# A change to a kernel

A Trainium2 kernel in raw Bass. Each change is traced through the code before it is run; then its result is given, and at the end why.

## The inputs

From the reference program:

~~~python
kernel_name = 'mk_xattn_ffn_d1_seqx_r4_3fc444'
~~~

The reference program's inputs, by name, type and shape:

~~~text
x: float32 [128, 128, 256]
ctx_1024: float32 [128, 128, 256]
L0_xattn_Wq: float32 [256, 256]
L0_xattn_Wk: float32 [256, 256]
L0_xattn_Wv: float32 [256, 256]
L0_xattn_lambda_q1: float32 [8]
L0_xattn_lambda_q2: float32 [8]
L0_xattn_lambda_k1: float32 [8]
L0_xattn_lambda_k2: float32 [8]
L0_ffn_gate_w: float32 [16, 256]
L0_ffn_w_gate: float32 [16, 256, 128]
L0_ffn_w_up: float32 [16, 256, 128]
L0_ffn_w_down: float32 [16, 128, 256]
L0_ffn_ws_gate: float32 [256, 128]
L0_ffn_ws_up: float32 [256, 128]
L0_ffn_ws_down: float32 [128, 256]
~~~

## The kernel

This version passes the check below. Parts that the changes do not touch are left out, as marked.

~~~python
from contextlib import ExitStack
import concourse.bass as bass
from concourse import mybir
ALU = mybir.AluOpType
ACT = mybir.ActivationFunctionType
AX = mybir.AxisListType
F32 = mybir.dt.float32
BF16 = mybir.dt.bfloat16
F32R = mybir.dt.float32r
U32 = mybir.dt.uint32
I32 = mybir.dt.int32
P = 128
HEADS = 16
SUB = 2 * HEADS
PARTS = 3
ROWS = 48
# ... lines 17 to 29 stand in the diff
    def plus(self, n):
        return Step(self.k, self.off + n, self.unroll)
    def idx(self):
        return self.off if self.k is None else self.k * self.unroll + self.off
    def par(self):
        return self.off % 2
    def pair(self):
        return Step(self.k, self.off // 2, self.unroll // 2)
    def is_in(self, lo, hi):
        return self.k is not None or lo <= self.off < hi
def program(nc, x, ctxT, lq1, lk1, lq2, lk2, wqT, wkT, wvT, gate_wT, w_gu, w_dn, ws_gu, ws_dn, out):
    NB, _, D = x.shape
    NS = NB // 2
    T = NB * P
    NT = TOPK * T // P + gate_wT.shape[-1]
    E = gate_wT.shape[-1]
    CAP = T
    DK = D // P
    SHH = SUB // 2
    DH = D // HEADS
# ... lines 50 to 57 stand in the diff
    x2_g = x2_dram.rearrange("(g u) p d -> g p u d", u=2)
    stack_dram = nc.dram_tensor("stack_dram", (2, 2, 2, ROWS, SHH, SW), BF16, kind="Internal").ap()
    max_dram = nc.dram_tensor("max_dram", (2, 2, 2, 2, SHH, P), BF16, kind="Internal").ap()
    N_ROWS = E * CAP
    rows_dram = nc.dram_tensor("rows_dram", (N_ROWS, D), F32, kind="Internal").ap()
    tags_dram = nc.dram_tensor("tags_dram", (N_ROWS, 2), F32, kind="Internal").ap()
    routed_dram = nc.dram_tensor("routed_dram", (T * TOPK, D), F32, kind="Internal").ap()
    routed_g = routed_dram.rearrange("(g u p k) d -> g p u (k d)", u=2, p=P, k=TOPK)
    out_g = out.rearrange("(g u) p d -> g p u d", u=2)
    with ExitStack() as st:
        def sb(name, shape, dt=F32):
            return st.enter_context(nc.sbuf_tensor(name, shape, dt))
        def ps(name):
            return st.enter_context(nc.psum_tensor(name, [P, 512], F32))
        def sem(name):
            return st.enter_context(nc.semaphore(name))
        st_ps = [ps(f"st_ps{i}") for i in range(2)]
        mx_ps = [ps(f"mx_ps{i}") for i in range(2)]
        o_ps = [ps(f"o_ps{i}") for i in range(2)]
        ms_ps = [ps(f"ms_ps{i}") for i in range(2)]
        tp_ps, gu_ps, hp_ps, eo_ps = st_ps, mx_ps, o_ps, ms_ps
        with ExitStack() as first_st:
# ... lines 80 to 85 left out
            stacks = first_sb("stacks", [P, 4 * SHH * SW // 2])
            spare = first_sb("spare", [P, E * D + DK * 2 * HID + D])
            x_in = first_sb("x_in", [P, 2, D])
            c_in = first_sb("c_in", [P, DK, SW])
            x_res = [first_sb(f"x_res{i}", [P, 2, D]) for i in range(2)]
            xn = first_sb("xn", [P, 2, D])
            xnT = first_sb("xnT", [P, 2, DK, SW])
            cT = [first_sb(f"cT{i}", [P, 2, DK, SW]) for i in range(2)]
# ... lines 94 to 117 left out
        lam_p = sb("lam_p", [P, 2, HALF])
        lam_s = sb("lam_s", [P, 2])
        lam_e = sb("lam_e", [P, 2])
        coef = sb("coef", [P, SHH])
        ident = sb("ident", [P, P])
        identb = sb("identb", [P, P], BF16)
        upper = sb("upper", [P, P], BF16)
        onesb = sb("onesb", [P, P], BF16)
        iota_e = sb("iota_e", [P, E])
        neghalf = sb("neghalf", [P, 2])
        taken = [0]
        def carve(words, pattern, **sizes):
            taken[0] += words
            return spare[:, taken[0] - words:taken[0]].rearrange(pattern, **sizes)
        def carve_parts():
            taken[0] += PARTS * 256
            return spare.bitcast(BF16)[:, 2 * taken[0] - PARTS * 512:2 * taken[0]].rearrange("p (r n) -> p r n", r=PARTS)
        def stack(n):
            return stacks.bitcast(BF16)[:, n * SHH * SW:(n + 1) * SHH * SW].rearrange("p (j t) -> p j t", j=SHH)
        q_st, k_st = [stack(0), stack(1)], [stack(2), stack(3)]
        prob = [carve(512, "p n -> p n") for _ in range(4)]
# ... lines 139 to 150 stand in the diff
        h2 = [sb(f"h2_{i}", [P, 2, D]) for i in range(2)]
        h2T = sb("h2T", [P, DK, SW])
        bs1 = sb("bs1", [P, 2, 6])
        mv1 = sb("mv1", [P, 2, 2])
        ve1 = sb("ve1", [P, 2])
        bs2 = sb("bs2", [P, 2, 6])
        mv2 = sb("mv2", [P, 2, 2])
        ve2 = sb("ve2", [P, 2])
        mv_all = sb("mv_all", [P, NS, 4])
        ez = sb("ez", [P, 2 * E])
        ez1 = sb("ez1", [P, 2 * E])
        score = sb("score", [P, 2, E])
        top = sb("top", [P, 2, 8])
        topi = sb("topi", [P, 2, 8], U32)
        topf = sb("topf", [P, 2, TOPK])
# ... lines 166 to 211 left out
        d_eo = [sem(f"d_eo{i}") for i in range(4)]
        d_tok = [sem(f"d_tok{i}") for i in range(4)]
        d_got = [sem(f"d_got{i}") for i in range(4)]
        d_out = [sem(f"d_out{i}") for i in range(2)]
        v_tab, p_tab, v_row = sem("v_tab"), sem("p_tab"), sem("v_row")
        p_tp, a_tp = [sem("p_tp2"), sem("p_tp3")], [sem("a_tp2"), sem("a_tp3")]
        p_gu, a_gate = [sem("p_gu2"), sem("p_gu3")], [sem("a_gate2"), sem("a_gate3")]
        v_hid, p_hp = [sem("v_hid2"), sem("v_hid3")], [sem("p_hp2"), sem("p_hp3")]
        a_hT, p_eo = [sem("a_hT2"), sem("a_hT3")], [sem("p_eo2"), sem("p_eo3")]
        g_ones = sem("g_ones")
        a_w1, v_w1, v_xl, v_cl = sem("a_w1"), sem("v_w1"), sem("v_xl"), sem("v_cl")
        v_tl, v_hl = [sem("v_tl2"), sem("v_tl3")], [sem("v_hl2"), sem("v_hl3")]
        a_wh, v_wl = sem("a_wh"), sem("v_wl")
        v_res = [sem("v_res2"), sem("v_res3")]
        v_s3, v_h3, g_a0, g_a1, v_all = sem("v_s3"), sem("v_h3"), sem("g_a0"), sem("g_a1"), sem("v_all")
# ... lines 227 to 238 stand in the diff
        g_set, v_xn, g_qb, g_qs, g_kb, g_ks = (sem("g_set"), sem("v_xn"), sem("g_qb"), sem("g_qs"),
                                               sem("g_kb"), sem("g_ks"))
        g_att, g_x2, v_h2, g_r1, g_r2 = sem("g_att"), sem("g_x2"), sem("v_h2"), sem("g_r1"), sem("g_r2")
        passed = sem("passed")
        SETUP = 17
        N_W = 8
        PW = 2 * 3 * 16
        STK = 4 * 16
        MR = 2 * 16
        SCAT = 2 * 2 * TOPK * 16
        RT = 12
        first, lo, hi, end = -3, 4, NS - 4, NS + 2
        def wait(eng, sem, inc, s, j=0, last=None, plain=False):
            if s.k is None:
                v = inc * s.off + j
                if last is not None:
                    v = min(v, inc * last)
                if v > 0:
                    eng.wait_ge(sem, v)
            else:
                eng.wait_ge(sem, s.k * (s.unroll * inc) + (inc * s.off + j))
                if plain or eng.engine in (mybir.EngineType.SP, mybir.EngineType.Pool):
                    eng.sem_inc(passed, 1)
# ... lines 262 to 306 left out
        def _(sp):
# ... lines 308 to 313 left out
            def step(it):
                a, b, d, ln = it.plus(2), it.plus(1), it.plus(-1), it.plus(3)
                p = it.par()
                if it.k is None and it.off == 0:
                    sp.wait_ge(g_set, SETUP)
                    sp.dma_start(rows_dram.rearrange("(e n) d -> n e d", e=E)[CAP - P:CAP],
                                 zeros[:, :].unsqueeze(1).to_broadcast([P, E, D])).then_inc(d_zero, 16)
                    sp.dma_start(tags_dram.rearrange("(e n) d -> n e d", e=E)[CAP - P:CAP],
                                 no_tag[:, :].unsqueeze(1).to_broadcast([P, E, 2])).then_inc(d_zero, 16)
# ... lines 323 to 337 left out
                if a.is_in(0, NS):
                    for n, (done, buf, landed) in enumerate(((g_qs, qp, d_qw), (g_ks, kp, d_kw))):
# ... lines 340 to 342 left out
                        for h in range(2):
                            rows = stack_dram[p, n, h].rearrange("(r d) j t -> (d j) r t", d=HALF)
                            part = buf[:, :, h * SW:(h + 1) * SW]
                            for r, m in ((0, 3), (3, 2), (5, 1)):
                                if n == 0:
                                    src = part[:, 0:m, :]
                                else:
                                    src = part[:, 3 - m:4 - m, :].to_broadcast([P, m, SW])
# ... lines 351 to 359 left out
                if a.is_in(0, NS):
                    wait(sp, p_st, NCH, it, NCH)
# ... lines 362 to 376 left out
            def max_rows(s, u):
                p = s.par()
# ... lines 379 to 420 left out
                if t.is_in(0, NB):
                    sp.dma_start(got_pair[t.off // 2 % 4][:, :, :],
                                 routed_g[bass.ds(t.pair().idx(), 1)].rearrange("g p u n -> (g p) u n")
                                 ).then_inc(d_got[t.off // 2 % 4], 16)
                t = j.plus(-2)
                if t.is_in(0, NB):
                    wait(sp, v_res[1], 1, t, 2)
                    sp.dma_start(out_g[bass.ds(t.pair().idx(), 1)].rearrange("g p u d -> (g p) u d"),
                                 res_pair[t.off // 2 % 2][:, :, :]).then_inc(d_out[t.off // 2 % 2], 16)
            token_steps(sp, token_step)
            for i in range(2):
                sp.wait_ge(d_out[i], 16 * (NB // 4))
        @block.tensor
        def _(pe):
            pe.wait_ge(d_w, 16 * N_W)
# ... lines 436 to 441 stand in the diff
                return pe.matmul(out_ps, rnd(still[1]), rnd(moving[0]), start=False, stop=stop)
            def scores(s, k):
                u, c = divmod(k, NCH // 2)
                h, p = c // 4, s.par()
                if c == 0:
                    wait(pe, d_m[u], MR, s, MR)
                for i in range(CHUNK):
                    j = CHUNK * (c % 4) + i
                    mm = pe.matmul(st_ps[k % 2][:, i * P:(i + 1) * P],
                                   k_st[p][64 * h:64 * h + KROWS, j, u * P:(u + 1) * P],
# ... lines 452 to 469 stand in the diff
                if k == 0:
                    wait(pe, d_stk, STK, s, STK)
                wait(pe, v_red, NCH, s, k - 1)
                for i in range(CHUNK):
                    j = CHUNK * (c % 4) + i
                    mm = pe.matmul(mx_ps[k % 2][:, i * P:(i + 1) * P],
                                   q_st[p][64 * h:64 * h + ROWS, j, u * P:(u + 1) * P],
                                   k_st[p][64 * h:64 * h + ROWS, j, u * P:(u + 1) * P], start=True, stop=True)
                mm.then_inc(p_mx, 1)
            def turn_max(s, u, bank):
                wait(pe, v_mx, 2, s, u + 1, plain=True)
                pe.transpose(bank.bitcast(BF16)[0:2 * SUB, 0:P], mxp[:, u, :], identb[:, :]).then_inc(p_mT, 1)
            def turn(src, bank, done):
                for u in range(2):
                    for h in range(DK):
                        mm = pe.transpose(bank[:, h * SW + u * P:h * SW + (u + 1) * P], src[:, u, h * P:(h + 1) * P],
                                          ident[:, :])
                mm.then_inc(done, 1)
            def project(n, src, bank, done):
                for m in range(2):
                    for h in range(DK):
                        mm = product(bank[:, m * SW:(m + 1) * SW],
                                     [w[:, n, h, m * P:(m + 1) * P] for w in (w_hi, w_lo)],
                                     [src[:, i, h, :] for i in range(2)], h == 0, h == DK - 1)
                mm.then_inc(done, 1)
            def side(it, k):
                a, b, d, r = it.plus(2), it.plus(1), it.plus(-1), it.plus(-2)
                do_a, do_b, do_d = a.is_in(0, NS), b.is_in(0, NS), d.is_in(0, NS)
# ... lines 498 to 504 left out
                if k == 3 and do_b:
                    if do_a:
                        wait(pe, v_xl, 1, a, 1)
                    else:
                        wait(pe, a_mT, 2, it, 1, last=NS)
                    wait(pe, v_cl, 1, b, 1)
                    for u in range(2):
                        for h in range(DK):
                            mm = product(M1[:, u * SW:(u + 1) * SW],
                                         [cT[b.par()][:, i, h, u * P:(u + 1) * P] for i in range(2)],
                                         [w[:, 2, h, :] for w in (w_hi, w_lo)], h == 0, h == DK - 1)
                    mm.then_inc(p_v, 1)
                if k == 4 and do_a:
                    wait(pe, v_xl, 1, a, 1)
                    wait(pe, a_mT, 2, it, 2, last=NS)
                    project(0, xnT, M0, p_q)
                if k == 5 and do_a:
# ... lines 522 to 535 stand in the diff
                        wait(pe, v_k, 1, a, 1)
# ... lines 537 to 543 stand in the diff
                        wait(pe, a_v, 1, b, 1, last=NS)
                        wait(pe, a_mT, 2, it, 1, last=NS)
                    wait(pe, a_h, 1, d, 1)
                    for u in range(2):
                        for h in range(DK):
                            mm = pe.matmul(M1[:, u * E:(u + 1) * E], h2T[:, h, u * P:(u + 1) * P], gw_sb[:, h, :],
                                           start=(h == 0), stop=(h == DK - 1))
                    mm.then_inc(p_lg, 1)
                if k == 11 and do_b:
                    wait(pe, v_pf, 1, r, 1)
                    wait(pe, a_e, 1, d, 1, last=NS)
                    if d.k is None and d.off < 0 and do_a:
                        wait(pe, v_k, 1, a, 1)
                    turn_max(b, 0, M1)
                if do_b:
                    for n in MAX_SLOTS.get(k, ()):
                        maxima(b, n)
            def step(it):
                d = it.plus(-1)
                for k in range(NCH):
                    cur, prev = it.is_in(0, NS), k < 2 and d.is_in(0, NS)
                    if cur or prev or k >= 2:
                        if it.is_in(0, NS + (1 if k < 2 else 0)):
# ... lines 567 to 577 stand in the diff
            pe.wait_ge(v_pf, NS)
            pe.transpose(M0[0:E, 0:P], count[:, :], ident[:, :]).then_inc(p_tab, 1)
            pe.wait_ge(v_tab, 10)
            pe.matmul(M1[0:E, 0:1], upto[:, :], tiles_n[:, :], start=True, stop=True).then_inc(p_tab, 1)
            pe.wait_ge(v_tab, 13)
            pe.matmul(M0[0:1, 0:NT], one_skip[:, 0:1], past[:, :], start=True, stop=True)
            pe.matmul(M1[0:1, 0:NT], one_skip[:, 1:2], past[:, :], start=True, stop=True).then_inc(p_tab, 1)
            pe.wait_ge(a_exp, NCH * NS)
            pe.wait_ge(v_red, NCH * NS)
            pe.wait_ge(v_cb, 4 * NS)
            pe.wait_ge(v_row, 3)
            pe.wait_ge(v_wl, len(pieces))
            def ffn(ph, n, j, turned, free_in, w_up, w_down):
                up = w_up(j.plus(1)) if j.plus(1).is_in(0, n) else None
                down = w_down(j.plus(-1)) if j.plus(-1).is_in(0, n) else None
                t = j.plus(2)
                if t.is_in(0, n):
                    turned(t)
                    for h in range(DK):
                        mm = pe.transpose(tp_ps[t.off % 2][:, h * P:(h + 1) * P],
                                          free_in(t)[:, h * P:(h + 1) * P], ident[:, :])
                    mm.then_inc(p_tp[ph], 1)
                t = j.plus(1)
                if t.is_in(0, n):
                    wait(pe, v_tl[ph], 1, t, 1)
                    for h in range(DK):
                        mm = product(gu_ps[t.off % 2][:, 0:2 * HID],
                                     [rows_T[t.off % 2][:, i, h * P:(h + 1) * P] for i in range(2)],
                                     up(h), h == 0, h == DK - 1)
                    mm.then_inc(p_gu[ph], 1)
                t = j
                if t.is_in(0, n):
                    wait(pe, v_hid[ph], 1, t, 1)
                    pe.transpose(hp_ps[t.off % 2][:, 0:P], hid[t.off % 2][:, :], ident[:, :]).then_inc(p_hp[ph], 1)
# ... lines 612 to 625 left out
                e = expert_of(t)
                return lambda h: [w[:, bass.ds(e, 1), h, :].rearrange("p e n -> p (e n)") for w in (w_gu_hi, w_gu_lo)]
            def routed_down(t):
                e = expert_of(t)
                return [w[:, bass.ds(e, 1), :].rearrange("p e n -> p (e n)") for w in (w_dn_hi, w_dn_lo)]
            expert_steps(pe, lambda j: ffn(0, NT, j, lambda t: wait_par(pe, d_row, 16, t),
                                           lambda t: tok_in[t.off % 8], routed_up, routed_down))
            token_steps(pe, lambda j: ffn(1, NB, j, lambda t: wait(pe, v_h3, 1, t, 1), lambda t: h3[t.off % 2],
                                          lambda t: lambda h: (ws_gu_hi[:, h, :], ws_gu_lo[:, h, :]),
                                          lambda t: (ws_dn_hi[:, :], ws_dn_lo[:, :])))
        @block.scalar
        def _(act):
            M0, M1 = ms_ps
            act.wait_ge(d_w, 16 * N_W)
            nc.scalar.activation(rnd(w_hi[:, :, :, :].rearrange("p w k n -> p (w k n)")),
# ... lines 641 to 646 stand in the diff
                nc.scalar.activation(mxT[u][:, :], bank.bitcast(BF16)[0:2 * SUB, 0:P], ACT.Copy).then_inc(a_mT, 1)
            def step(it):
                a, b, d = it.plus(2), it.plus(1), it.plus(-1)
                do_a, do_b, do_c, do_d = a.is_in(0, NS), b.is_in(0, NS), it.is_in(0, NS), d.is_in(0, NS)
                for k in range(NCH):
                    if do_c:
                        wait(act, p_st, NCH, it, k + 1)
# ... lines 654 to 659 stand in the diff
                        wait(act, p_xT, 1, a, 1)
                        wait(act, p_q, 1, a)
                        nc.scalar.activation(rnd(xnT[:, 0, :, :]), M1[:, :], ACT.Copy).then_inc(a_x, 1)
                    if k == 2 and do_a:
                        wait(act, d_c, 16, a, 16)
                        wait(act, p_v, 1, it, 1)
                        wait(act, p_k, 1, it, 1)
                        nc.scalar.activation(rnd(cT[a.par()][:, 0, :, :]), c_in[:, :, :], ACT.Copy).then_inc(a_c, 1)
# ... lines 668 to 674 stand in the diff
                    if k == 4 and do_a:
                        wait(act, p_q, 1, a, 1)
                        wait(act, d_qw, PW, a)
                        nc.scalar.activation(qp[:, 0, :], M0[:, :], ACT.Copy).then_inc(a_q, 1)
                    if k == 5 and do_a:
# ... lines 680 to 690 stand in the diff
                    if k == 11 and do_b:
                        copy_max(b, 0, M1)
            steps(act, step)
            act.wait_ge(d_we, 16 * (2 * lo + 2))
            act.wait_ge(p_mx, NCH * NS)
            act.wait_ge(p_st, NCH * NS)
            act.wait_ge(d_stk, STK * NS)
            for i in range(2):
                act.wait_ge(d_m[i], MR * NS)
            act.wait_ge(p_pv, NCH * NS)
            act.wait_ge(g_qs, NS)
            act.wait_ge(g_ks, NS)
            act.wait_ge(d_qw, PW * NS)
            act.wait_ge(d_kw, PW * NS)
            for weights, _, high in pieces:
                nc.scalar.activation(rnd(high), weights, ACT.Copy).then_inc(a_wh, 1)
            pad_rows(act, 1)
            def ffn(ph, n, j):
                t = j.plus(2)
                if t.is_in(0, n):
                    wait(act, p_tp[ph], 1, t, 1)
                    nc.scalar.activation(rnd(rows_T[t.off % 2][:, 0, :]), tp_ps[t.off % 2][:, 0:D],
                                         ACT.Copy).then_inc(a_tp[ph], 1)
                t = j.plus(1)
                if t.is_in(0, n):
                    wait(act, p_gu[ph], 1, t, 1)
                    nc.scalar.activation(gate[t.off % 2][:, :], gu_ps[t.off % 2][:, 0:HID],
                                         ACT.Silu).then_inc(a_gate[ph], 1)
                t = j
                if t.is_in(0, n):
                    wait(act, p_hp[ph], 1, t, 1)
                    nc.scalar.activation(rnd(hid_T[t.off % 2][:, 0, :]), hp_ps[t.off % 2][:, 0:P],
                                         ACT.Copy).then_inc(a_hT[ph], 1)
            expert_steps(act, lambda j: ffn(0, NT, j))
            token_steps(act, lambda j: ffn(1, NB, j))
        @block.vector
        def _(dve):
# ... lines 728 to 745 stand in the diff
                            w_in[:, :, :].rearrange("p w n -> p (w n)"),
                            w_hi[:, :, :, :].rearrange("p w k n -> p (w k n)"), ALU.subtract).then_inc(v_w1, 1)
            def turned_low(s, whole, a_done, parts, v_done):
                wait(dve, a_done, 1, s, 1)
                v.tensor_tensor(rnd(parts[:, 1, :, :].rearrange("p h t -> p (h t)")), whole,
                                parts[:, 0, :, :].rearrange("p h t -> p (h t)"), ALU.subtract).then_inc(v_done, 1)
            def rest(s, bank, a_done, part, tmp, g_done, v_done):
                wait(dve, a_done, 1, s, 1)
                wait(dve, g_done, 1, s)
                v.tensor_tensor(tmp[:, :], bank[:, :], part[:, 0, :], ALU.subtract).then_inc(v_done, 1)
            def reduce_max(s, k):
                u, c = divmod(k, NCH // 2)
                wait(dve, p_mx, NCH, s, k + 1)
                if c == 0:
                    wait(dve, v_mxa, 2, s, u - 1)
                v.tensor_reduce(mx[:, u, c * CHUNK:(c + 1) * CHUNK],
                                mx_ps[k % 2][:, :].rearrange("p (c n) -> p c n", c=CHUNK), AX.X,
                                ALU.max).then_inc(v_red, 1)
                if c == NCH // 2 - 1:
                    wait(dve, v_red, NCH, s, k + 1)
                    wait(dve, p_mT, 2, s, u - 1)
                    v.tensor_copy(mxp[:, u, 0:SUB], mx[:, u, :]).then_inc(v_mxa, 1)
                    wait(dve, v_mxa, 2, s, u + 1)
# ... lines 769 to 776 stand in the diff
                v.tensor_tensor(rlc[:, :], rl[:, :], coef[:, :], ALU.mult).then_inc(v_rlc, 1)
                wait(dve, v_rlc, 4, s, h + 1)
                wait(dve, g_att, 4, s, h - 1)
                v.tensor_tensor(o_sc[h % 2][:, :, :], o[:, :, 0:DH],
                                rlc[:, :].unsqueeze(2).to_broadcast([P, SHH, DH]), ALU.mult).then_inc(v_cb, 1)
            def stats(s, src, st_b, mv, ve, v_b, v_s, v_done):
                wait(dve, v_done, 2, s)
                for u in range(2):
                    v.bn_stats(st_b[:, u, :], src[:, u, :]).then_inc(v_b, 1)
                for u in range(2):
                    wait(dve, v_b, 2, s, u + 1, plain=True)
                    v.bn_aggr(mv[:, u, :], st_b[:, u, :]).then_inc(v_s, 1)
                wait(dve, v_s, 3, s, 2)
                v.tensor_scalar(ve[:, :], mv[:, :, 1], EPS, None, ALU.add).then_inc(v_s, 1)
            def norm(s, src, mv, dst, g_r, v_done):
# ... lines 792 to 795 left out
            def best_two(s):
                wait(dve, a_e, 1, s, 1)
                v.tensor_scalar(ez1[:, :], ez[:, :], 1.0, None, ALU.add).then_inc(v_rt, 1)
# ... lines 799 to 806 left out
                v.tensor_tensor(den[:, :], top[:, :, 0], top[:, :, 1], ALU.add).then_inc(v_rt, 1)
            def choice(s):
                wait(dve, v_rt, RT, s, 7)
                v.tensor_copy(topf[:, :, :], topi[:, :, 0:TOPK]).then_inc(v_rt, 1)
                v.tensor_scalar(den1[:, :], den[:, :], 1e-20, None, ALU.add).then_inc(v_rt, 1)
                wait(dve, v_rt, RT, s, 9)
                v.tensor_tensor(hot[:, :, :, :].rearrange("p u k e -> p (u k) e"),
                                iota_e[:, :].unsqueeze(1).to_broadcast([P, 2 * TOPK, E]),
                                topf[:, :, :].rearrange("p u k -> p (u k)").unsqueeze(2)
                                .to_broadcast([P, 2 * TOPK, E]), ALU.is_equal).then_inc(v_rt, 1)
# ... lines 817 to 819 left out
                v.tensor_tensor(hots[:, :, :], hot[:, :, 0, :], hot[:, :, 1, :], ALU.add).then_inc(v_hot, 1)
                v.scalar_tensor_tensor(
                    tag[s.par()][:, :, 1].rearrange("p (u k) -> p u k", u=2), top[:, :, 0:TOPK],
                    ROUTE_SCALE, rden[:, :].unsqueeze(2).to_broadcast([P, 2, TOPK]), ALU.mult,
                    ALU.mult).then_inc(v_rt, 1)
            def places(s):
# ... lines 826 to 828 left out
                v.tensor_tensor(base[:, 1, :], base[:, 0, :], tot[:, 0, :], ALU.add).then_inc(v_ps, 1)
                wait(dve, v_ps, 3, s, 1)
                v.tensor_tensor(pb[:, :, :], M1[:, 2 * E:4 * E].rearrange("p (u e) -> p u e", u=2), base[:, :, :],
                                ALU.add).then_inc(v_ps, 1)
                wait(dve, v_ps, 3, s, 2)
                v.tensor_tensor(base[:, 0, :], base[:, 1, :], tot[:, 1, :], ALU.add).then_inc(v_pf, 1)
                v.tensor_tensor(hotp[:, :, :, :], hot[:, :, :, :],
                                pb[:, :, :].unsqueeze(2).to_broadcast([P, 2, TOPK, E]), ALU.mult).then_inc(v_ps, 1)
            def positions(s):
                wait(dve, v_ps, 3, s, 3)
                v.tensor_reduce(posf[:, :], hotp[:, :, :, :].rearrange("p u k e -> p (u k) e"), AX.X,
                                ALU.add).then_inc(v_w, 1)
                wait(dve, v_w, 1, s, 1)
                wait(dve, v_pf, 1, s, 1)
                wait_par(dve, d_scat, SCAT, s.plus(-2))
                v.tensor_copy(posi[s.par()][:, :], posf[:, :]).then_inc(v_pos, 1)
            def step(it):
                a, b, d, ln, r = it.plus(2), it.plus(1), it.plus(-1), it.plus(3), it.plus(-2)
                do_a, do_b, do_d, do_ln, do_r = (a.is_in(0, NS), b.is_in(0, NS), d.is_in(0, NS), ln.is_in(0, NS),
                                                 r.is_in(0, NS))
                for k in range(NCH):
                    if k == 0 and do_r:
                        best_two(r)
                    if k == 1 and do_a:
# ... lines 853 to 863 stand in the diff
                        rest(a, M0, a_q, qp, q_rest, g_qs, v_q)
                    if k == 5 and do_a:
                        rest(a, M1, a_k, kp, k_rest, g_ks, v_k)
# ... lines 867 to 890 stand in the diff
            def tab(ins):
                ins.then_inc(v_tab, 1)
                n_tab[0] += 1
                dve.wait_ge(v_tab, n_tab[0])
            dve.wait_ge(v_pf, NS)
            tab(v.tensor_tensor(count[:, :], base[:, 0, :], cap_e[:, :], ALU.subtract))
            tab(v.tensor_scalar(full[:, :], count[0:1, :], float(CAP - P), None, ALU.is_gt))
            tab(v.scalar_tensor_tensor(room[:, :], full[:, :], float(1 << 20), base[0:1, 0, :], ALU.mult, ALU.add))
            tab(v.tensor_reduce(least[:, :], room[:, :], AX.X, ALU.min))
            tab(v.scalar_tensor_tensor(room[:, :], base[0:1, 0, :], least[:, 0:1], full[:, :], ALU.subtract,
                                       ALU.mult))
            tab(v.tensor_tensor(pad_f[:, :], base[0:1, 0, :], room[:, :], ALU.subtract))
            v.tensor_copy(pad_tab[:, :], pad_f[:, :]).then_inc(v_row, 1)
            dve.wait_ge(p_tab, 1)
            tab(v.tensor_scalar(tiles_n[:, :], M0[0:E, 0:1], float(P - 1), None, ALU.add))
# ... lines 906 to 908 left out
            tab(v.tensor_scalar(one_skip[:, 1:2], tiles_n[:, :], float(-P), float(CAP), ALU.mult, ALU.add))
# ... lines 910 to 914 left out
            tab(v.scalar_tensor_tensor(row_f[:, :], iota_t[0:1, :], float(P), M1[0:1, 0:NT], ALU.mult, ALU.add))
# ... lines 916 to 953 left out
            def token_step(j):
# ... lines 955 to 970 left out
                if t.is_in(0, NB):
# ... lines 972 to 976 left out
                    v.tensor_tensor(res[t.off % 4][:, :], eo_ps[t.off % 2][:, 0:D], acc_pair[t.off // 2 % 2][:, t.off % 2, :],
                                    ALU.add).then_inc(v_res[1], 1)
            token_steps(dve, token_step)
        @block.gpsimd
        def _(gp):
            g = nc.gpsimd
            n = 0
            for ins in ([g.memset(ident[:, :], 0.0), g.memset(identb[:, :], 0.0), g.memset(upper[:, :], 1.0),
                         g.memset(onesb[:, :], 1.0), g.memset(neghalf[:, :], -0.5), g.memset(coef[:, :], 1.0),
# ... lines 986 to 990 left out
            for m in (ident, identb):
# ... lines 992 to 1008 left out
                            pattern=[[1, E]], channel_multiplier=-1).then_inc(g_set, 1)
            assert n + 7 == SETUP
            for i in range(2):
                g.memset(k_st[i][:, :, :], -1.0).then_inc(g_ones, 1)
            gp.wait_ge(g_set, SETUP)
            def deviation(s, ve, mv, v_s, g_r):
                wait(gp, v_s, 3, s, 3)
                g.tensor_tensor(mv[:, :, 1], ve[:, :], neghalf[:, :], ALU.pow).then_inc(g_r, 1)
            def split(s, tmp, part, v_done, g_b, g_done, landed):
                wait(gp, v_done, 1, s, 1)
                wait(gp, landed, PW, s)
                g.tensor_copy(part[:, 1, :], tmp[:, :]).then_inc(g_b, 1)
                wait(gp, g_b, 1, s, 1)
                g.tensor_tensor(part[:, 2, :], tmp[:, :], part[:, 1, :], ALU.subtract).then_inc(g_done, 1)
            def residual(s, h):
                u, m = divmod(h, 2)
# ... lines 1025 to 1032 stand in the diff
                    wait_par(gp, d_x2, 16, s.plus(-2))
                    wait(gp, v_h2, 2, s.plus(-1))
                g.tensor_tensor(x2[p][:, u, m * P:(m + 1) * P].rearrange("p (h d) -> p h d", d=DH), att[:, :, :],
                                x_res[p][:, u, m * P:(m + 1) * P].rearrange("p (h d) -> p h d", d=DH),
                                ALU.add).then_inc(g_x2, 1)
            def numbers(s):
                wait_par(gp, d_scat, SCAT, s.plus(-2))
                wait(gp, g_num, 1, s)
                g.tensor_copy(tag[s.par()].bitcast(U32)[:, :, 0], number[:, :]).then_inc(g_tag, 1)
                wait(gp, g_tag, 1, s, 1)
                g.tensor_scalar(number[:, :], number[:, :], float(TOPK * SW), None, ALU.add).then_inc(g_num, 1)
            def scatter(s, u):
                p = s.par()
                if s.k is None and s.off == 0:
                    gp.wait_ge(d_zero, 32)
# ... lines 1048 to 1059 left out
            def step(it):
                a, d, ln, r = it.plus(2), it.plus(-1), it.plus(3), it.plus(-2)
                do_c = it.is_in(0, NS)
# ... lines 1063 to 1068 left out
                if do_c:
# ... lines 1070 to 1072 left out
                if do_c:
# ... lines 1074 to 1078 left out
                if do_c:
# ... lines 1080 to 1092 left out
            def token_step(j):
                t = j
                if t.is_in(0, NB) and t.off % 2 == 0:
                    two = got_pair[t.off // 2 % 4]
                    wait_par(gp, d_got, 16, t.pair())
                    g.tensor_tensor(two[:, :, 0:D], two[:, :, 0:D], two[:, :, D:2 * D], ALU.add).then_inc(g_a0, 2)
# ... lines 1099 to 1101 left out
                    g.tensor_tensor(acc_pair[t.off // 2 % 2][:, :, :], two[:, :, 0:D],
                                    tok_pair[t.off // 2 % 4][:, :, :], ALU.add).then_inc(g_a1, 2)
# ... lines 1104 to 1141 left out
~~~

## The check

Each version is built for the chip and then run in the instruction-level simulator with its race detector on. The run must end, and the outputs must be finite and agree with the reference within bounds. A version can fail by a data race, a semaphore race, a deadlock, NaN or inf, wrong values, a read of memory that it has not written, or a refusal by the build. The simulator fills memory that was never written with NaN and refuses most reads of bytes that still belong to an earlier tile.

## Change 1, to the kernel above

~~~diff
--- before.py
+++ after.py
@@ -17,13 +17,15 @@
 KROWS = ROWS + 2
 CHUNK = 4
 NCH = 2 * SUB // CHUNK
-WIDE_HEADS = 7
+SLOT = 32
 LAMBDA_INIT = 0.8
 EPS = 1e-5
 ROUTE_SCALE = 2.5
 TOPK = 2
-MAX_SLOTS = {4: [0, 1], 5: [2, 3], 6: [4], 7: [5], 8: [6], 9: [7], 10: [8], 11: [9], 12: [10, 11], 13: [12],
-             14: [13, 14], 15: [15]}
+MAX_SLOTS = {4: [0, 1], 5: [2], 6: [3, 4], 7: [5], 8: [6, 7], 9: [8], 10: [9, 10], 11: [11], 12: [12, 13], 13: [14],
+             14: [15]}
+COMBINE_AT = (8, 12, 15)
+TURN_AT = (7, 11, 15)
 class Step:
     def __init__(self, k, off, unroll=2):
         self.k, self.off, self.unroll = k, off, unroll
@@ -50,8 +52,7 @@
     HALF = DH // 2
     SW = 2 * P
     HID = w_dn.shape[0]
-    VW = 2 * HEADS * (DH + 1)
-    WIDE = WIDE_HEADS * (DH + 1)
+    VW = 2 * HEADS * SLOT
     assert NS % 2 == 0 and NB >= 28 and E % 4 == 0 and NT % 8 == 0 and CAP < 32768 and DK == 2 and HALF * SHH == P and HID == P and NT <= 512
     x_g = x.rearrange("(g u) p d -> g p u d", u=2)
     x2_dram = nc.dram_tensor("x2_dram", (NB, P, D), F32, kind="Internal").ap()
@@ -139,12 +140,13 @@
         qp, kp = carve_parts(), carve_parts()
         q_rest, k_rest = carve(512, "p n -> p n"), carve(512, "p n -> p n")
         assert taken[0] <= E * D + DK * 2 * HID + D
-        v_sb = [sb(f"v_sb{i}", [P, VW + WIDE]) for i in range(2)]
+        v_sb = [sb(f"v_sb{i}", [P, VW]) for i in range(2)]
         mx = sb("mx", [P, 2, SUB])
         mxp = sb("mxp", [P, 2, 2 * SUB], BF16)
         mxT = [sb(f"mxT{i}", [2 * SUB, P], BF16) for i in range(2)]
         rl = sb("rl", [P, SHH])
         rlc = sb("rlc", [P, SHH])
+        oT = [sb(f"oT{i}", [P, SHH // 8, 2 * P]) for i in range(2)]
         o_sc = [sb(f"o_sc{i}", [P, SHH, DH]) for i in range(2)]
         att = sb("att", [P, SHH // 2, DH])
         x2 = [sb(f"x2_{i}", [P, 2, D]) for i in range(2)]
@@ -227,12 +229,12 @@
         g_num, g_tag = sem("g_num"), sem("g_tag")
         p_xT, p_v, p_q, p_k = sem("p_xT"), sem("p_v"), sem("p_q"), sem("p_k")
         p_hT, p_lg, p_pf, p_mT = sem("p_hT"), sem("p_lg"), sem("p_pf"), sem("p_mT")
-        p_st, p_pv, p_mx = sem("p_st"), sem("p_pv"), sem("p_mx")
+        p_st, p_pv, p_mx, p_o, a_o = sem("p_st"), sem("p_pv"), sem("p_mx"), sem("p_o"), sem("a_o")
         a_x, a_c, a_v, a_q, a_k = sem("a_x"), sem("a_c"), sem("a_v"), sem("a_q"), sem("a_k")
         a_h, a_e, a_mT, a_exp, a_lam = sem("a_h"), sem("a_e"), sem("a_mT"), sem("a_exp"), sem("a_lam")
         v_q, v_k, v_red, v_mx, v_s1, v_s2 = (sem("v_q"), sem("v_k"), sem("v_red"), sem("v_mx"), sem("v_s1"),
                                              sem("v_s2"))
-        v_mxa, v_ps = sem("v_mxa"), sem("v_ps")
+        v_mxa, v_ps, v_zero = sem("v_mxa"), sem("v_ps"), sem("v_zero")
         v_rl, v_rlc, v_cb, v_b1, v_b2, v_lam = (sem("v_rl"), sem("v_rlc"), sem("v_cb"), sem("v_b1"), sem("v_b2"),
                                                 sem("v_lam"))
         v_rt, v_hot, v_pf, v_pos, v_w = sem("v_rt"), sem("v_hot"), sem("v_pf"), sem("v_pos"), sem("v_w")
@@ -436,6 +438,7 @@
             pe.wait_ge(g_set, SETUP)
             pe.wait_ge(v_w1, 1)
             M0, M1 = ms_ps
+            OT, TO = o_ps
             def product(out_ps, still, moving, start, stop):
                 pe.matmul(out_ps, rnd(still[0]), rnd(moving[0]), start=start, stop=False)
                 pe.matmul(out_ps, rnd(still[0]), rnd(moving[1]), start=False, stop=False)
@@ -452,18 +455,27 @@
                                    q_st[p][64 * h:64 * h + KROWS, j, u * P:(u + 1) * P], start=True, stop=True)
                 mm.then_inc(p_st, 1)
             def attend(s, k):
-                u, c = divmod(k, NCH // 2)
-                if k == 0:
-                    wait(pe, a_v, 1, s, 1)
-                if c % 4 == 0:
-                    wait(pe, v_cb, 4, s, k // 4 - 1)
-                for i in range(CHUNK):
-                    sub = CHUNK * c + i
-                    at = (sub % SHH) * (DH + 1)
-                    own = (u * HEADS + sub // 2) * (DH + 1)
-                    mm = pe.matmul(o_ps[(k // 4) % 2][:, at:at + WIDE], prob[k % 4][:, i * P:(i + 1) * P],
-                                   v_sb[s.par()][:, own:own + WIDE], start=True, stop=True)
-                mm.then_inc(p_pv, 1)
+                for kk in (k, k + 1):
+                    u, c = divmod(kk, NCH // 2)
+                    if kk == 0:
+                        wait(pe, a_v, 1, s, 1)
+                    if kk % 4 == 0:
+                        wait(pe, a_o, 4, s, kk // 4)
+                    gg = kk // 2 % 2
+                    for i in range(2):
+                        g = 2 * (kk % 2) + i
+                        mm = pe.matmul(OT[SLOT * g:SLOT * (g + 1), gg * SW:(gg + 1) * SW],
+                                       v_sb[s.par()][:, (u * HEADS + 2 * c + i) * SLOT:(u * HEADS + 2 * c + i + 1) * SLOT],
+                                       prob[kk % 4][:, i * SW:(i + 1) * SW], start=True, stop=True)
+                    mm.then_inc(p_pv, 1)
+            def turn_out(s, h):
+                wait(pe, a_o, 4, s, h + 1)
+                wait(pe, v_cb, 4, s, h)
+                for gg in range(2):
+                    for i in range(2):
+                        mm = pe.transpose(TO[:, (2 * gg + i) * P:(2 * gg + i + 1) * P], oT[h % 2][:, gg, i * P:(i + 1) * P],
+                                          ident[:, :])
+                mm.then_inc(p_o, 1)
             def maxima(s, k):
                 u, c = divmod(k, NCH // 2)
                 h, p = c // 4, s.par()
@@ -522,14 +534,14 @@
                     wait(pe, a_v, 1, b, 1)
                     wait(pe, v_cl, 1, a, 1)
                     project(1, cT[a.par()], M1, p_k)
-                if k == 6 and do_d:
+                if k == 8 and do_d:
                     if do_a:
                         wait(pe, v_q, 1, a, 1)
                     else:
                         wait(pe, a_mT, 2, it, 2, last=NS)
                     wait(pe, v_h2, 2, d, 2)
                     turn(h2[d.par()], M0, p_hT)
-                if k == 7 and r.is_in(0, NS):
+                if k == 9 and r.is_in(0, NS):
                     if not do_d:
                         wait(pe, a_e, 1, d)
                     if do_a:
@@ -537,7 +549,7 @@
                     wait(pe, v_hot, 1, r, 1)
                     pe.matmul(M1[:, 2 * E:4 * E], upper[:, :], hots[:, :, :], start=True, stop=True)
                     pe.matmul(M1[:, 4 * E:6 * E], onesb[:, :], hots[:, :, :], start=True, stop=True).then_inc(p_pf, 1)
-                if k == 7 and do_d:
+                if k == 9 and do_d:
                     if do_a:
                         wait(pe, v_k, 1, a, 1)
                     else:
@@ -567,11 +579,15 @@
                             wait(pe, a_exp, NCH, it, k - 1)
                     if cur:
                         scores(it, k)
-                    if prev:
-                        attend(d, NCH + k - 2)
-                    elif cur and k >= 2:
-                        attend(it, k - 2)
                     side(it, k)
+                    if k == 1 and prev:
+                        attend(d, NCH - 2)
+                    elif k % 2 and k > 1 and cur:
+                        attend(it, k - 3)
+                    if k == 3 and d.is_in(0, NS):
+                        turn_out(d, 3)
+                    if k in TURN_AT and cur:
+                        turn_out(it, TURN_AT.index(k))
             steps(pe, step)
             pe.wait_ge(v_tab, 1)
             pe.wait_ge(a_e, NS)
@@ -641,6 +657,11 @@
                                  w_in[:, :, :].rearrange("p w n -> p (w n)"), ACT.Copy).then_inc(a_w1, 1)
             act.wait_ge(v_lam, 2)
             nc.scalar.activation(lam_e[:, :], lam_s[:, :], ACT.Exp).then_inc(a_lam, 1)
+            def copy_out(s, h):
+                wait(act, p_pv, NCH, s, 4 * (h + 1))
+                wait(act, p_o, 4, s, h - 1)
+                nc.scalar.activation(oT[h % 2][:, :, :].rearrange("p g n -> p (g n)"), o_ps[0][:, :],
+                                     ACT.Copy).then_inc(a_o, 1)
             def copy_max(s, u, bank):
                 wait(act, p_mT, 2, s, u + 1)
                 wait(act, d_mw[u], 16, s)
@@ -654,6 +675,10 @@
                         wait(act, p_pv, NCH, it, k - 3)
                         nc.scalar.activation(prob[k % 4][:, :], st_ps[k % 2][:, :], ACT.Exp,
                                              scale=float(HALF) ** -0.5).then_inc(a_exp, 1)
+                    if k == 1 and do_d:
+                        copy_out(d, 3)
+                    if k in (5, 9, 13) and do_c:
+                        copy_out(it, k // 4 - 1)
                     if k == 1 and do_c:
                         copy_max(it, 1, M0)
                     if k == 0 and do_a:
@@ -668,7 +693,7 @@
                     if k == 3 and do_b:
                         wait(act, p_v, 1, b, 1)
                         wait(act, p_pv, NCH, it)
-                        nc.scalar.activation(v_sb[b.par()][:, 0:VW].rearrange("p (u h d) -> p u h d", u=2,
+                        nc.scalar.activation(v_sb[b.par()][:, :].rearrange("p (u h d) -> p u h d", u=2,
                                                                               h=HEADS)[:, :, :, 0:DH],
                                              M1[:, :].rearrange("p (u h d) -> p u h d", u=2, h=HEADS),
                                              ACT.Copy).then_inc(a_v, 1)
@@ -680,11 +705,11 @@
                         wait(act, p_k, 1, a, 1)
                         wait(act, d_kw, PW, a)
                         nc.scalar.activation(kp[:, 0, :], M1[:, :], ACT.Copy).then_inc(a_k, 1)
-                    if k == 6 and do_d:
+                    if k == 8 and do_d:
                         wait(act, p_hT, 1, d, 1)
                         wait(act, p_lg, 1, d)
                         nc.scalar.activation(h2T[:, :, :], M0[:, :], ACT.Copy).then_inc(a_h, 1)
-                    if k == 7 and do_d:
+                    if k == 9 and do_d:
                         wait(act, p_lg, 1, d, 1)
                         wait(act, v_rt, RT, d)
                         nc.scalar.activation(ez[:, :], M1[:, 0:2 * E], ACT.Exp, scale=-1.0).then_inc(a_e, 1)
@@ -728,18 +753,20 @@
             v = nc.vector
             M0, M1 = ms_ps
             for i in range(2):
-                v.memset(v_sb[i][:, :], 1.0)
+                v.memset(v_sb[i][:, :], 0.0).then_inc(v_zero, 1)
+                dve.wait_ge(v_zero, i + 1)
+                v.memset(v_sb[i][:, :].rearrange("p (h d) -> p h d", d=SLOT)[:, :, DH:DH + 1], 1.0)
             dve.wait_ge(d_w, 16 * N_W)
             v.tensor_tensor(lam_p[:, :, :], lam_in[:, 0:2, :], lam_in[:, 2:4, :], ALU.mult).then_inc(v_lam, 1)
             dve.wait_ge(v_lam, 1)
             v.tensor_reduce(lam_s[:, :], lam_p[:, :, :], AX.X, ALU.add).then_inc(v_lam, 1)
             dve.wait_ge(a_lam, 1)
             dve.wait_ge(g_set, SETUP)
-            cf = coef[:, :].rearrange("p (h two) -> p h two", two=2)
+            cf = coef[:, :].rearrange("p (g two h) -> p g two h", g=2, two=2)
             v.tensor_scalar(lam_p[:, 0, 0:1], lam_e[:, 1:2], lam_e[:, 0:1], -LAMBDA_INIT, ALU.subtract,
                             ALU.add).then_inc(v_lam, 1)
             dve.wait_ge(v_lam, 3)
-            v.tensor_copy(cf[:, :, 1], lam_p[:, 0, 0:1].to_broadcast([P, SHH // 2])).then_inc(v_lam, 1)
+            v.tensor_copy(cf[:, :, 1, :], lam_p[:, 0, 0:1].unsqueeze(2).to_broadcast([P, 2, SHH // 4])).then_inc(v_lam, 1)
             dve.wait_ge(v_lam, 4)
             dve.wait_ge(a_w1, 1)
             v.tensor_tensor(rnd(w_lo[:, :, :, :].rearrange("p w k n -> p (w k n)")),
@@ -769,8 +796,8 @@
                     v.tensor_tensor(mxp[:, u, SUB:2 * SUB], mx[:, u, :], mxp[:, u, 0:SUB],
                                     ALU.subtract).then_inc(v_mx, 1)
             def combine(s, h):
-                o = o_ps[h % 2][:, 0:SHH * (DH + 1)].rearrange("p (s d) -> p s d", s=SHH)
-                wait(dve, p_pv, NCH, s, 4 * (h + 1))
+                o = o_ps[1][:, :].rearrange("p (s d) -> p s d", s=SHH)
+                wait(dve, p_o, 4, s, h + 1)
                 wait(dve, v_cb, 4, s, h)
                 v.reciprocal(rl[:, :], o[:, :, DH]).then_inc(v_rl, 1)
                 wait(dve, v_rl, 4, s, h + 1)
@@ -853,11 +880,11 @@
                         turned_low(a, M1[:, :], a_x, xnT, v_xl)
                     if k == 3 and do_a:
                         turned_low(a, c_in[:, :, :].rearrange("p k t -> p (k t)"), a_c, cT[a.par()], v_cl)
-                    if k == 1 and do_d:
+                    if k == 3 and do_d:
                         combine(d, 3)
                     if k == 2 and do_r:
                         choice(r)
-                    if k == 3 and do_d:
+                    if k == 5 and do_d:
                         wait(dve, g_x2, 4, d, 4)
                         stats(d, x2[d.par()], bs2, mv2, ve2, v_b2, v_s2, v_h2)
                     if k == 4 and do_a:
@@ -867,24 +894,24 @@
                     if do_b:
                         for n in MAX_SLOTS.get(k, ()):
                             reduce_max(b, n)
-                    if k == 4 and do_d:
+                    if k == 6 and do_d:
                         wait_par(dve, d_scat, SCAT, d.plus(-2))
                         if d.k is not None or d.off >= 2:
                             wait(dve, p_hT, 1, d.plus(-1))
                         norm(d, x2[d.par()], mv2, h2[d.par()], g_r2, v_h2)
                         v.tensor_copy(mv_all[:, bass.ds(d.idx(), 1), :].rearrange("p g c -> p (g c)"),
                                       mv2[:, :, :].rearrange("p u c -> p (u c)")).then_inc(v_all, 1)
-                    if k in (6, 11, 13) and it.is_in(0, NS):
-                        combine(it, (6, 11, 13).index(k))
+                    if k in COMBINE_AT and it.is_in(0, NS):
+                        combine(it, COMBINE_AT.index(k))
                     if k == 7 and do_ln:
                         wait(dve, d_x, 16, ln, 16)
                         stats(ln, x_in, bs1, mv1, ve1, v_b1, v_s1, v_xn)
                     if k == 8 and do_ln:
                         wait(dve, p_xT, 1, ln)
                         norm(ln, x_in, mv1, xn, g_r1, v_xn)
-                    if k == 9 and do_r:
+                    if k == 11 and do_r:
                         places(r)
-                    if k == 10 and do_r:
+                    if k == 12 and do_r:
                         positions(r)
             steps(dve, step)
             n_tab = [0]
@@ -1025,8 +1052,9 @@
                 p = s.par()
                 wait(gp, v_cb, 4, s, h + 1)
                 wait(gp, g_x2, 4, s, h)
-                two = o_sc[h % 2][:, :, :].rearrange("p (h two) d -> p h two d", two=2)
-                g.tensor_tensor(att[:, :, :], two[:, :, 0, :], two[:, :, 1, :], ALU.add).then_inc(g_att, 1)
+                two = o_sc[h % 2][:, :, :].rearrange("p (g two h) d -> p g two (h d)", g=2, two=2)
+                g.tensor_tensor(att[:, :, :].rearrange("p (g h) d -> p g (h d)", g=2), two[:, :, 0, :], two[:, :, 1, :],
+                                ALU.add).then_inc(g_att, 1)
                 wait(gp, g_att, 4, s, h + 1)
                 if h == 0:
                     wait_par(gp, d_res, 16, s)
~~~

### Trace

1. The diff, hunk by hunk.
- Constants: `WIDE_HEADS` goes and `SLOT = 32` comes. `MAX_SLOTS` is re-dealt, and `COMBINE_AT`/`TURN_AT` are new.
- `VW` becomes 2·16·32 = 1024.
- `v_sb` becomes [P, 1024] and `oT` is two [P, 2, 256] tiles.
- Semaphores `p_o`, `a_o` and `v_zero` are new.
- PE: `attend` writes bank `o_ps[0]` in 32-partition slots, and `turn_out` transposes into `o_ps[1]`.
- PE side: the h2 turn moves from k=6 to 8; prefix and logits move from 7 to 9. `side` now precedes `attend`.
- ACT: `copy_out` (OT to `oT`) is new; the h2T copy moves to 8 and the exp to 9.
- DVE: memsets of `v_sb`, the `coef` layout, and `combine` from `o_ps[1]` on `p_o`. Moves: `combine(d, 3)` 1→3, stats 3→5, norm 4→6, `places` 9→11, `positions` 10→12.
- Pool: `residual` uses a new layout.

2. Layout of `attend`. Chunk kk has `c = kk % 8`. Its prob columns `i*SW:(i+1)*SW` hold subs 4c+2i and 4c+2i+1, both of head 2c+i, and the stationary slice is that head's 32 columns. The output is [32, 256] at partitions 0, 32, 64 or 96, columns `gg*256`. These start partitions are legal column tiles in the Trainium skill's TensorE page. Four chunks fill the [128, 512] bank exactly, with no accumulation.

3. Is the order right after the transpose? `TO` column block 2gg+i holds four slots of 32, so s = 8gg+4i+g. The local head is 2(2gg+g//2)+g%2 = 4gg+g. `coef` viewed as "(g two h)" and `residual` viewed as "(g two h) d" agree with that. Broadcast [P,1,1] to [P,2,4] matches `cf[:, :, 1, :]`. The layout holds.

4. Unwritten bytes in `v_sb`? The full memset to 0.0 is waited on by `dve.wait_ge(v_zero, i + 1)`, then column DH is set to 1.0, and ACT fills 0:DH. Columns 17 to 31 stay zero, so the 32-wide slots carry no NaN. The denominator sits at `o[:, :, DH]` as `combine` expects.

5. Probabilities. At PE step 3, `wait(pe, a_exp, NCH, it, k - 1)` asks for two exps, and `attend(it, 0)` reads chunks 0 and 1. At step 15 it asks for 14 and reads 12 and 13. At step 1 of the next trip it asks for 16·it and reads 14 and 15 of d. Exp k waits for `p_pv` of k-3, which releases `prob[k % 4]`. Enough in each case.

6. OT and oT reuse. `attend` at kk%4==0 waits `a_o` ≥ 4s+kk//4, so the previous copy is complete. `copy_out(s, h)` waits for `p_pv` 4(h+1) and `p_o` ≥ 4s+h-1, so `oT[h % 2]` from h-2 has been transposed. `turn_out` waits for `a_o` ≥ 4s+h+1 and `v_cb` ≥ 4s+h, so `o_ps[1]` is free. `combine` waits for `p_o` ≥ 4s+h+1. The two banks are guarded.

7. Do those waits form a cycle? Group 0: attend chunks 2, 3 at PE step 5; copy at ACT 5; turn at PE 7; combine at DVE 8. Group 1: 9, 9, 11, 12. Group 2: 13, 13, 15, 15. Group 3: 1, 1, 3, 3 of the next trip. Each source precedes its consumer in the printed order. No cycle comes from this chain alone.

8. The moved `places(r)`. It is the producer of `v_pf`: `v.tensor_tensor(base[:, 0, :], base[:, 1, :], tot[:, 1, :], ALU.add).then_inc(v_pf, 1)`. On PE, the unchanged block at k=11 says `wait(pe, v_pf, 1, r, 1)` and then `turn_max(b, 0, M1)`. Formerly the producer ran at DVE k=9, two steps before. Now both stand at k=11. What does DVE do at k=11 before `places`?

9. In the DVE step, `if do_b: for n in MAX_SLOTS.get(k, ()): reduce_max(b, n)` comes before `if k == 11 and do_r: places(r)`. The new table has `11: [11]`. `reduce_max(b, 11)` begins with `wait(dve, p_mx, NCH, s, k + 1)`, that is `p_mx` ≥ 16b+12.

10. Who raises `p_mx` to that value? `maxima` is the producer, called on PE at the end of `side`: `if do_b: for n in MAX_SLOTS.get(k, ()): maxima(b, n)`. At k=11 this stands after the `turn_max` block. So PE must pass the `v_pf` wait before it issues `maxima(b, 11)`.

11. Real numbers: the first trip with r in range is it=2, so r=0 and b=3, with NS at least 14. It lies in the straight-line part since `lo` is 4, so the wait value is 1·0+1 = 1. Before PE k=11 the new table has issued `maxima` at k=4 (0,1), 5 (2), 6 (3,4), 7 (5), 8 (6,7), 9 (8), 10 (9,10): eleven of them. `p_mx` is 48+11 = 59. DVE needs 60.

12. Could either side pass? PE waits for `v_pf` ≥ 1. Only `places(0)` gives it, and DVE's queue holds it behind `reduce_max(3, 11)`. DVE waits for `p_mx` 60, which only `maxima(3, 11)` gives, behind PE's wait. Both queues issue in order. For it below 2, r is negative and the `wait` helper emits nothing because v is not positive, so earlier trips pass.

13. Was the old version free of this? There `places` was at 9. By DVE k=9 the reduces needed `maxima` up to slot 7, all issued by PE k=9 or earlier. PE's prefix at step 7 fed it. The wait at 11 was then met, so the cycle comes from the change.

14. Remaining places, briefly. The prefix and logits at PE 9 wait for `v_k`, from DVE 5, when do_a holds. h2 at PE 8 waits for `v_h2` from norm at DVE 6. ACT 9 copies the logits after `p_lg`. Space grows by 2·361·4 + 2·2048 = 6984 bytes per partition, and the total cannot be formed here. None of these stops the run before the cycle.

15. Weighing. The cycle between PE k=11 and DVE k=11 is certain on every schedule at it=2, and no earlier race or bad value was found. The forecast is a deadlock: PE on `v_pf` ≥ 1, DVE on `p_mx` ≥ 60.

Verdict before the run: it deadlocks (chance of passing: 3 in 100).

### Result

The version deadlocked.

~~~text
DeadlockException: Deadlock detected!
simulate(): machine quiescent with 6 timeline(s) still parked — deadlock:
  Core 0: PE waits for DVE, DVE waits for PE.
  The program has branches, so an instruction said to be still to come may never run.
  Core 0: PE is stuck at I-2591 (EventSemaphore, just before kernel.py:493): v_pf (Sem236) is 0 and must be >= 1. DVE I-9544 (TensorTensor, kernel.py:861) would add 1, but comes 4 instructions after I-9537, where DVE is stuck; 9 more instructions would add to it.
  Core 0: DVE is stuck at I-9537 (TensorReduce, kernel.py:788): p_mx (Sem206) is 59 and must be >= 60. PE I-2597 (Matmult, kernel.py:487) would add 1, but comes 5 instructions after I-2591, where PE is stuck; 100 more instructions would add to it.
  Core 0: SP is stuck at I-237 (EventSemaphore, just before kernel.py:382): a_mT (Sem216) is 6 and must be >= 7. ACT I-7733 (Activation, kernel.py:668) would add 1, but comes 1 instruction after I-7732, where ACT is stuck; 13 more instructions would add to it.
  Core 0: ACT is stuck at I-7732 (EventSemaphore, just before kernel.py:668): p_mT (Sem203) is 6 and must be >= 7. PE I-2592 (Matmult, kernel.py:493) would add 1, but comes 1 instruction after I-2591, where PE is stuck; 13 more instructions would add to it.
  Core 0: PL is stuck at I-11988 (EventSemaphore, just before kernel.py:1056): v_cb (Sem230) is 9 and must be >= 10. DVE I-9557 (TensorTensor, kernel.py:807) would add 1, but comes 12 instructions after I-9537, where DVE is stuck; 30 more instructions would add to it.
~~~

## Trying a fix

Steps 8 to 12 found this cycle: PE stuck on `v_pf` 0 of 1, DVE on `p_mx` 59 of 60. A repair has to issue `places(r)` before `reduce_max(b, 11)`; step 10 does that and still follows PE's prefix at step 9.

~~~diff
--- before.py
+++ after.py
@@ -910,5 +910,5 @@
                         wait(dve, p_xT, 1, ln)
                         norm(ln, x_in, mv1, xn, g_r1, v_xn)
-                    if k == 11 and do_r:
+                    if k == 10 and do_r:
                         places(r)
                     if k == 12 and do_r:
~~~

Before `places(r)`, DVE then needs maxima only up to slot 10, which PE issues by step 10, and the prefix from step 9. PE can pass `v_pf` at step 11 and issue slot 11. `positions` at 12 still follows. No count or space changes. The risk is a left-out wait in `places` or Pool's left-out order around the scatter, or a fault in the new output layout that the deadlock hid; these look unlikely. Chance of passing: 84 in 100.

The patched version passed the check.

The pass confirms that `places(r)` at DVE k=10 breaks the cycle; the patched version was not run on a chip. The fault is cured by moving the producer, with no wait added. One of the two steps by which the change delayed `places` is given up, and with it slack after PE's prefix at k=9. The cause's "has to issue `places(r)` before `reduce_max(b, 11)`" is too strict: issuing `maxima(b, 11)` before PE's `v_pf` wait would also break the cycle.

## Why change 1 failed

The deciding rule comes from the code and the message: on an in-order queue, a wait must not precede work that its own producer, or anything queued before that producer, needs. In the first kernel `places` ran at DVE k=9, where the reduces before it needed maxima only up to slot 7, so PE's wait at k=11 could be met. A chip would hang too; the Trainium skill's page on debugging hangs lists unsatisfiable waits as a cause.

The trace in hindsight. The forecast was right, and by the true cause. Steps 8 to 12 decided it.

One false detail, step 14: "ACT 9 copies the logits". That instruction is `ACT.Exp` with `scale=-1.0` into `ez`. It has no bearing on the hang.

The patched version leaves the new layout, the `oT` and bank reuse and the `v_sb` zeroing unchanged, so the simulator accepts what steps 2 to 7 closed. Step 14 leans partly on left-out lines: the body of `norm`.

To carry over. When a producer or a wait is moved in a software pipeline, follow both queues in issue order, within the step and across steps: nothing queued before the producer may need work queued after the wait. Here work that PE issues after the wait was needed by what DVE runs before the producer.
